# A change to a kernel

A Trainium2 kernel in raw Bass. Each change is traced through the code before it is run; then its result is given, and at the end why.

## The inputs

The reference program's inputs, by name, type and shape:

~~~text
x: float32 [64, 128, 256]
ctx_1024: float32 [64, 128, 256]
L0_xattn_W_q: float32 [256, 256]
L0_xattn_b_q: float32 [256]
L0_xattn_W_k: float32 [256, 256]
L0_xattn_b_k: float32 [256]
L0_xattn_W_v: float32 [256, 256]
L0_xattn_b_v: float32 [256]
L0_xattn_W_out: float32 [256, 256]
L0_xattn_b_out: float32 [256]
L0_ffn_W1: float32 [8, 256, 1024]
L0_ffn_b1: float32 [8, 1024]
L0_ffn_W2: float32 [8, 512, 256]
L0_ffn_b2: float32 [8, 256]
L0_ffn_Wr: float32 [256, 8]
L0_ffn_br: float32 [8]
~~~

## The kernel

This version passes the check below. Parts that the changes do not touch are left out, as marked.

~~~python
import math
from contextlib import ExitStack
import concourse.bass as bass
from concourse import mybir
F32 = mybir.dt.float32
F32R = mybir.dt.float32r
BF16 = mybir.dt.bfloat16
I32 = mybir.dt.int32
U32 = mybir.dt.uint32
ALU = mybir.AluOpType
ACT = mybir.ActivationFunctionType
AX_X = mybir.AxisListType.X
P = 128
D = 256
KC = D // P
H = 16
DH = D // H
E = 8
TOPK = 2
F = 512
FC = F // P
EPS = 1e-5
SCALE = DH ** -0.5
GB = 4
LB = 8
HC = 4
NCH = H // HC
ROW = 272
TOK, GATE = D, D + 1
EB = 2 * P
ET = EB // P
C_ID, C_TRI, C_ONE, C_I8, C_BASE, C_THR, C_BLK, C_T8, C_P, C_PAR, C_END = 0, 128, 256, 384, 392, 400, 464, 608, 672, 673, 675
C_BQ, C_BK, C_BV, C_WR, C_ALL = 675, 677, 679, 681, 700
DT = 32
LG, RK, CN = D, D + 32, D + 96
# ... lines 36 to 56 stand in the diff
        return t * per + (per if done is None else done)
    def groups(t, per=1):
        return (t // GB + 1) * per
    def pairs(t, per=1):
        return (t // 2 + 1) * per
# ... lines 62 to 80 stand in the diff
        def sb(name, shape, dt):
            return ctx.enter_context(nc.sbuf_tensor(name, shape, dt))
        def overlaid(name, first, second):
            pair, need = [], 0
            for tiles in (first, second):
                with ExitStack() as part:
                    pair.append([part.enter_context(nc.sbuf_tensor(*tile)) for tile in tiles])
                need = max(need, sum(math.prod(shape[1:]) for _, shape, _ in tiles))
            sb(name, [P, need], F32)
            return pair
        bank = [ctx.enter_context(nc.psum_tensor(f"bank{i}", [P, 512], F32)) for i in range(8)]
        (w_in, x_in, c_in, xn, t_hi, t_lo, w_hi3, w_lo3), (w2l, w2h, xh, xl, yg) = overlaid(
            "inputs_then_w2",
            [("w_in", [P, 4, KC, D], F32), ("x_in", [P, LB, D], F32), ("ctx_T", [P, 2, KC, GB * P], F32), ("xn", [P, LB, D], F32),
             ("t_hi", [P, 2, 4, GB * P], F32R), ("t_lo", [P, 2, 4, GB * P], F32R),
             ("w_hi", [P, 3, KC, D], F32R), ("w_lo", [P, 3, KC, D], F32R)],
            [("w2_lo", [P, E * FC * D], F32R), ("w2_hi", [P, E * FC * D], F32R),
             ("block_T_hi", [P, 2, KC, EB], F32R), ("block_T_lo", [P, 2, KC, EB], F32R), ("y_gated", [P, 2, ET, D], F32)])
        (qT0, qT1, kT, va, pT, nmr), (w1r1, w1h1, w1l1, ah, al, sa, ac, b2g) = overlaid(
            "heads_then_blocks",
            [("q_T0", [P, 3, GB * P], F32), ("q_T1", [P, 2, GB * P], F32), ("k_T_by_parity", [P, 2, KC, 2, GB * P], F32),
             ("v_ones", [P, LB, H, 32], F32), ("probs_T", [P, NCH, 512], F32), ("minus_max_rows", [P, 2, HC * P], BF16)],
# ... lines 103 to 114 stand in the diff
        s_carry = sem("carry_added")
        bke = sb("bk_by_parity", [P, KC, 2], F32)
# ... lines 117 to 128 left out
        nm1 = sb("ln1_minus_mean", [P, 2], F32)
        nb1 = sb("ln1_shift", [P, 2, 2], F32)
# ... lines 131 to 144 stand in the diff
        ve2 = sb("ln2_var_eps", [P, 1], F32)
# ... lines 146 to 153 stand in the diff
        ixf = sb("top_idx_f", [P, GB, TOPK], F32)
        oh = sb("onehot", [P, GB, TOPK, E], F32)
# ... lines 156 to 184 left out
        s_top = sem("top_vals_done"); s_ix = sem("top_idx_done"); s_ixf = sem("top_idx_f_done"); s_oh = sem("onehot_done")
        s_mask = sem("mask_done"); s_gd = sem("gate_diff_done"); s_ge = sem("gate_exp_done")
        s_gden = sem("gate_den_done"); s_g1 = sem("gate1_done"); s_g2 = sem("gate2_done"); s_gg = sem("gates_oh_done")
        s_rk = sem("rank_done"); s_tp = sem("rank_read"); s_dsel = sem("dest_sel_done"); s_dstf = sem("dest_f_done")
        s_route = sem("routing_done"); s_zero = sem("v_zeroed"); s_zro = sem("zeros_set"); s_ones = sem("ones_set"); s_sc = sem("rows_scattered"); s_free = sem("row_buffers_free")
        b1r = sb("b1_rows", [E * 2 * FC, P], F32)
# ... lines 191 to 208 stand in the diff
        w1h0 = sb("w1_hi0", [P, KC, 2 * F], F32R)
        w1l0 = sb("w1_lo0", [P, KC, 2 * F], F32R)
        w1r, w1h, w1l = (w1r0, w1r1), (w1h0, w1h1), (w1l0, w1l1)
# ... lines 212 to 217 stand in the diff
        s_w2 = [sem(f"w2_expert{e}_loaded") for e in range(E)]; s_w2h = sem("w2_hi_done"); s_w2l = sem("w2_lo_done"); s_w2lp = sem("w2_lo_by_pool")
        s_pad = sem("idle_rows_ready"); s_pd = sem("idle_rows_stored")
        s_ld = [sem(f"block_loaded{k}") for k in range(2)]
        s_w1 = [[sem(f"block_w1_part{c}_loaded{k}") for c in range(KC)] for k in range(2)]; s_w1h = sem("block_w1_hi"); s_w1l = sem("block_w1_lo")
        s_meta = sem("block_meta_read"); s_bT = sem("block_T_done"); s_bh = sem("block_hi_done"); s_bl = sem("block_lo_done")
# ... lines 223 to 228 stand in the diff
            def load_x(t):
                if real(t - LB):
                    sp.wait_ge(s_xn, count(t - LB))
                sp.dma_start(x_in[:, t % LB, :], x[t]).then_inc(s_ldx[t % LB], 16)
# ... lines 233 to 249 left out
            def slot(t):
                if real(t - 3):
                    sp.wait_ge(s_x2, count(t - 3))
                    sp.dma_start(out[(t - 3) * P:(t - 2) * P, :], x2[:, (t - 3) % 2, :]).then_inc(s_x2d[(t - 3) % 2], 16)
                if real(t - 1):
                    if real(t - 3):
                        sp.wait_ge(s_xb, count(t - 3))
                    sp.dma_start(xres[:, (t - 1) % 2, :], x[t - 1]).then_inc(s_ldr[(t - 1) % 2], 16)
                if real(t + 14):
                    load_x(t + 14)
                if t % GB == 0 and real(t + 3 * GB):
                    load_c(t // GB + 3)
                if real(t):
                    sp.wait_ge(s_mT, count(t))
                    for part in range(2):
# ... lines 265 to 271 stand in the diff
                sp.dma_start(xb[:, u % 2], xs[bass.ds(r, EB), :].rearrange("(t p) c -> p t c", p=P)).then_inc(s_ld[u % 2], 16)
            def load_w1(i, u):
                e = sp.value_load(tab[0:1, 0, bass.ds(blk(i, u), 1)], min_val=0, max_val=E - 1)
                for c in range(KC):
                    if has(i, u - 2):
                        sp.wait_ge(s_w1h, upto(i, u - 2, KC, c + 1))
# ... lines 278 to 299 stand in the diff
                    sp.wait_ge(s_free, EARLY)
                    load_rows(0, 0)
                    load_rows(0, 1)
                if t == NB:
                    sp.wait_ge(s_pv, count(NB - 1, NCH))
                    load_w1(0, 1)
            before()
            for t in range(NB + 1):
                slot(t)
                prepare(t)
# ... lines 310 to 316 stand in the diff
            def split3(dst, a_hi, a_lo, b_hi, b_lo):
                n = len(a_hi)
                for c in range(n):
                    mm(dst, a_hi[c], b_hi[c], start=(c == 0), stop=False)
                    mm(dst, a_hi[c], b_lo[c], start=False, stop=False)
                    last = mm(dst, a_lo[c], b_hi[c], start=False, stop=(c == n - 1))
                return last
            def to_T(t, bk):
                pe.wait_ge(s_xn, count(t))
                for c in range(KC):
                    last = nc.tensor.transpose(bk[:, c * P:(c + 1) * P], xn[:, t % LB, c * P:(c + 1) * P], ident)
# ... lines 328 to 452 left out
            def slot(t):
# ... lines 454 to 494 left out
                if real(t - 1):
                    pv(t - 1, 2)
# ... lines 497 to 509 stand in the diff
                    at = side * F + (HM * half + m) * P
                    dst = bk[:, m * EB:(m + 1) * EB]
                    for c in range(KC):
                        mm(dst, w1h[k][:, c, at:at + P], xh[:, k, c, :], start=(c == 0), stop=False)
                        mm(dst, w1h[k][:, c, at:at + P], xl[:, k, c, :], start=False, stop=False)
                        last = mm(dst, w1l[k][:, c, at:at + P], xh[:, k, c, :], start=False, stop=(c == KC - 1))
                return last
# ... lines 517 to 523 stand in the diff
                        h, l = (a[:, u % 2, c, t * P:(t + 1) * P] for a in (ah, al))
                        at = e * (FC * D) + c * D
                        mm(dst, h, w2h[:, bass.ds(at, D)], start=(c == 0), stop=False)
                        mm(dst, h, w2l[:, bass.ds(at, D)], start=False, stop=False)
                        last = mm(dst, l, w2h[:, bass.ds(at, D)], start=False, stop=(c == FC - 1))
# ... lines 529 to 539 stand in the diff
                    pe.wait_ge(s_ac, upto(i, u - 1, FC, HM * (half + 1)))
# ... lines 541 to 559 stand in the diff
                if t == 56:
                    pe.wait_ge(s_b1l, 16)
                    pe.wait_ge(s_xl, NB)
                    nc.tensor.transpose(bank[6][:, 0:E * 2 * FC], b1r[:], ident[0:E * 2 * FC, 0:E * 2 * FC]).then_inc(s_b1t, 1)
# ... lines 564 to 566 left out
            for k in range(GB + 1):
                if k == 0:
# ... lines 569 to 576 stand in the diff
                q, par = t % GB, (t // GB) % 2
# ... lines 578 to 586 left out
            def qk_out(g, o, bk):
# ... lines 588 to 593 left out
                if o < 2:
                    dst = qT0[:, g % 3, :] if o == 0 else qT1[:, g % 2, :]
# ... lines 596 to 712 left out
            def x_hi(i, u):
                act.wait_ge(s_bT, upto(i, u))
                if has(i, u - 2):
                    act.wait_ge(s_g, upto(i, u - 2, 2))
                nc.scalar.activation(xh[:, u % 2].rearrange("p c n -> p (c n)"), bank[5][:, :], ACT.Copy).then_inc(s_bh, 1)
            def silu(i, u, half):
                act.wait_ge(s_a, upto(i, u, 2, half + 1))
                act.wait_ge(s_meta, upto(i, u))
                for m in range(HM):
# ... lines 722 to 724 left out
                    nc.scalar.activation(sa[:, c, :], bank[2 * half][:, m * EB:(m + 1) * EB], ACT.Silu,
                                         bias=b1c[:, u % 2, c:c + 1]).then_inc(s_sa, 1)
            def gated_bias(i, u):
# ... lines 728 to 733 left out
                for t in range(ET):
                    nc.scalar.activation(b2g[:, u % 2, t, :], b2r[:, bass.ds(e * D, D)], ACT.Copy,
                                         scale=gt[:, u % U, t:t + 1]).then_inc(s_bg, 1)
            def act_hi(i, u, half):
                act.wait_ge(s_ac, upto(i, u, FC, HM * (half + 1)))
                if has(i, u - 2):
# ... lines 740 to 745 stand in the diff
                silu(0, 0, 1)
                x_hi(0, 1)
# ... lines 748 to 751 left out
            def expert_slot(i, u):
                if has(i, u + 1):
                    w1_hi(i, u + 1)
                silu(i, u, 0)
# ... lines 756 to 762 stand in the diff
                if 56 <= t < 60:
# ... lines 764 to 766 left out
                    for e in range(2 * (t - 56), 2 * (t - 55)):
                        act.dma_start(w2l[:, e * FC * D:(e + 1) * FC * D].bitcast(F32).rearrange("p (c n) -> p c n", c=FC),
# ... lines 769 to 776 stand in the diff
                prepare(t)
            slot(NB + 1)
# ... lines 779 to 782 left out
            for k in range(GB + 1, GB + 3):
                expert_slot(k // U, k % U)
            act.wait_ge(s_prow, 1)
# ... lines 786 to 792 stand in the diff
            def ln1_stats(t):
# ... lines 794 to 1070 left out
            def meta(i, u):
                dve.wait_ge(s_ld[u % 2], upto2(i, u))
                if has(i, u - U):
                    dve.wait_ge(s_add, upto(i, u - U, 16 * ET))
                V.tensor_copy(tk[:, u % U, :], xb[:, u % 2, :, TOK].bitcast(I32))
                e = dve.value_load(tab[0:1, 0, bass.ds(blk(i, u), 1)], min_val=0, max_val=E - 1)
                for t in range(ET):
                    V.tensor_copy(gt[:, u % U, t:t + 1], xb[:, u % 2, t, bass.ds(e + GATE, 1)])
                V.tensor_copy(b1c[:, u % 2, :], b1T[:, bass.ds(e * (2 * FC), 2 * FC)]).then_inc(s_meta, 1)
            def x_lo(i, u):
                dve.wait_ge(s_bh, upto(i, u))
                V.tensor_tensor(xl[:, u % 2].rearrange("p c n -> p (c n)"), bank[5][:, :],
                                xh[:, u % 2].rearrange("p c n -> p (c n)").bitcast(F32), ALU.subtract).then_inc(s_bl, 1)
            def mult(i, u, half):
# ... lines 1085 to 1097 left out
            def gate(i, u):
                dve.wait_ge(s_meta, upto(i, u))
                dve.wait_ge(s_bg, upto(i, u, ET))
                if has(i, u - 2):
                    dve.wait_ge(s_add, upto(i, u - 2, 16 * ET))
                for t in range(ET):
# ... lines 1104 to 1109 stand in the diff
                ins.then_inc(s_t, 1)
# ... lines 1111 to 1120 stand in the diff
                step(V.tensor_tensor(scr, consts[:, C_T8:C_T8 + E * E].rearrange("p (e k) -> p e k", e=E),
                                     src.rearrange("p (o k) -> p o k", o=1).to_broadcast([P, E, E]), ALU.mult))
# ... lines 1123 to 1181 stand in the diff
                last_routing(between)
                w1_lo(0, 1)
# ... lines 1184 to 1186 left out
                act_lo(0, 0, 1)
            def expert_slot(i, u, between=None):
# ... lines 1189 to 1204 stand in the diff
                    early_blocks()
                if t == 55:
# ... lines 1207 to 1229 left out
            last_sums(NB + 1)
            first_slot(NB + 1)
# ... lines 1232 to 1242 stand in the diff
            def rstd(s_ve, s_pr, s_done, n, ve, mean, half, minus, rstd, shift):
                pool.wait_ge(s_ve, n)
                G.tensor_tensor(minus, zero[:, 0:half], mean, ALU.subtract).then_inc(s_pr, 1)
                G.tensor_tensor(rstd, ve, mhalf[:, 0:half], ALU.pow).then_inc(s_pr, 1)
# ... lines 1247 to 1260 left out
            def scatter(t):
                for k in range(TOPK):
                    G.indirect_dma_start(out=xs[:, :],
                                         out_offset=bass.IndirectOffsetOnAxis(
# ... lines 1265 to 1286 left out
            def slot(t):
# ... lines 1288 to 1307 left out
                if real(t - 2):
# ... lines 1309 to 1311 left out
                    G.tensor_tensor(cl[:], cT[:], ch[:].bitcast(F32), ALU.subtract).then_inc(s_cl, 1)
                if t % 2 == 1 and real(t + 11):
                    rstd1(t + 11)
# ... lines 1315 to 1326 stand in the diff
                    at = (2 * e + half) * FC * D // 2
                    sl = slice(at, at + FC * D // 2)
                    G.tensor_tensor(w2l[:, sl], w2l[:, sl].bitcast(F32), w2h[:, sl].bitcast(F32), ALU.subtract).then_inc(s_w2lp, 1)
# ... lines 1330 to 1342 left out
            for b in range(NB - GB, NB):
                k = GB - 1 + b - (NB - GB)
# ... lines 1345 to 1358 stand in the diff
    c[:, C_TRI:C_TRI + P] = r[:, None] < r[None, :]
# ... lines 1360 to 1366 stand in the diff
    c[:, C_P] = r
# ... lines 1368 to 1370 left out
def kernel(**inputs):
# ... lines 1372 to 1375 left out
    arrays, args = {}, []
    NB = inputs["x"].shape[0]
    full = {n: _np.asarray(inputs[n]) for n in inputs}
    by_pair = _np.arange(D).reshape(NCH, KC, 2 * DH).transpose(1, 0, 2).reshape(-1)
    for n in ("L0_xattn_W_q", "L0_xattn_W_k", "L0_xattn_b_q", "L0_xattn_b_k"):
        full[n] = full[n][by_pair]
# ... lines 1382 to 1388 left out
    laid["constants"] = _np.concatenate([shape_constants(NB), *columns, router, spare], axis=1)
# ... lines 1390 to 1396 stand in the diff
~~~

## The check

Each version is built for the chip and then run in the instruction-level simulator with its race detector on. The run must end, and the outputs must be finite and agree with the reference within bounds. A version can fail by a data race, a semaphore race, a deadlock, NaN or inf, wrong values, a read of memory that it has not written, or a refusal by the build. The simulator fills memory that was never written with NaN and refuses most reads of bytes that still belong to an earlier tile. The race detector takes semaphore waits and drains, with what follows from them, as order. Queue order serves between TensorE's matmuls and transposes, except in the row-tile case below; on another engine it does not order a compute instruction's write after an earlier compute instruction's read, whatever the distance. It also counts as data races, when nothing orders them, two engines on one PSUM bank and 32-partition quadrant, reads included; two matmuls from different row tiles of one tiling mode into one bank and quadrant; and two Pool instructions in which different Q7 cores both read or both write the same 16 partitions, the cores being counted from each operand's start partition. A wait on an engine's compute instruction covers its earlier compute instructions. Most reads of SBUF or PSUM bytes last written under another tensor's name are refused, padding included.

## Change 1, to the kernel above

~~~diff
--- before.py
+++ after.py
@@ -36,21 +36,23 @@
 M = 16
 def sizes(NB):
     T = NB * P
-    REG = T + EB
-    NBLK = (T * TOPK + E * (EB - 1)) // EB
-    return T, REG, NBLK
+    REG = T + P
+    NF = T * TOPK // EB - (E - 1)
+    NH = (T * TOPK - NF * EB + E * (P - 1)) // P
+    return T, REG, NF, NH
 def moe_layer(nc, x, ctxT, wqT, wkT, wvT, woT, bo, w1, b1, w2, b2, br, cst, out):
     NB = x.shape[0]
-    T, REG, NT = sizes(NB)
+    T, REG, NF, NH = sizes(NB)
     NI = NB // LB
     U = 4
-    NTURN = -(-NT // U)
-    NTH = T // EB
+    TURN0, LAST = M // U, NF // U
+    NTH = T // EB + 1
     HM = FC // 2
     EARLY = NB * 3 // 4
     assert NB % LB == 0 and NI >= 3 and M % U == 0 and EARLY % GB == 0
     assert (EARLY * P * TOPK - E * (EB - 1)) // EB >= M
-    xs = nc.dram_tensor("routed_rows", (E * REG + EB, ROW), F32, kind="Internal").ap()
+    assert NF == LAST * U + 1 and NH == 2 * (LAST - TURN0) + 1
+    xs = nc.dram_tensor("routed_rows", (E * REG + P, ROW), F32, kind="Internal").ap()
     def real(t):
         return 0 <= t < NB
     def count(t, per=1, done=None):
@@ -62,19 +64,44 @@
     def blk(i, u):
         return i * U + u
     def has(i, u):
-        return not isinstance(i, int) or 0 <= i * U + u < NT
+        return not isinstance(i, int) or 0 <= i * U + u < NF
     def upto(i, u, per=1, done=None):
         return i * (U * per) + (u * per + (per if done is None else done))
     def upto2(i, u):
         return i * (U // 2 * 16) + (u // 2 + 1) * 16
-    def turns(eng, slot, begun):
+    def half_behind(i, u):
+        if isinstance(i, int) and blk(i, u) < M:
+            return None
+        if isinstance(i, int) and i == LAST:
+            return 0
+        return u // 2 if u % 2 == 1 else None
+    def half_ahead(i, u):
+        if isinstance(i, int) and blk(i, u) <= M:
+            return None
+        return u // 2 - 1 if u % 2 == 0 else None
+    def block_ahead(i, w):
+        return 0 if isinstance(i, int) and i == LAST and w == 0 else 2 * w + 1
+    def half(i, w):
+        return i * 2 + (w - 2 * TURN0)
+    def has_half(i, w):
+        return not isinstance(i, int) or half(i, w) >= 0
+    def half_upto(i, w, per=1, done=None):
+        return i * (2 * per) + ((w - 2 * TURN0) * per + (per if done is None else done))
+    def turn(slot, half_slot, i):
+        for w in range(2):
+            slot(i, 2 * w)
+            slot(i, 2 * w + 1)
+            half_slot(i, w)
+    def turns(eng, slot, half_slot, begun, unrolled=0):
         for b in range(begun, M):
             slot(b // U, b % U)
-        with eng.Fori(M // U, NTURN - 1) as i:
-            for u in range(U):
-                slot(i, u)
-        for u in range(NT - U * (NTURN - 1)):
-            slot(NTURN - 1, u)
+        turn(slot, half_slot, TURN0)
+        with eng.Fori(TURN0 + 1, LAST - unrolled) as i:
+            turn(slot, half_slot, i)
+        for i in range(LAST - unrolled, LAST):
+            turn(slot, half_slot, i)
+        slot(LAST, 0)
+        half_slot(LAST, 0)
     with ExitStack() as ctx:
         def sem(name):
             return ctx.enter_context(nc.semaphore(name))
@@ -103,12 +130,18 @@
             [("w1_raw1", [P, KC, 2 * F], F32), ("w1_hi1", [P, KC, 2 * F], F32R), ("w1_lo1", [P, KC, 2 * F], F32R),
              ("act_hi", [P, 2, FC, EB], F32R), ("act_lo", [P, 2, FC, EB], F32R), ("silu_a", [P, FC, EB], F32),
              ("act", [P, FC, EB], F32), ("block_b2_gated", [P, 2, ET, D], F32)])
+        (xr, ct, cn, cT, ch, cl, nT, wo_hi, wo_lo, xrb), (hw1, hxb, hxT, hsa, hac, hah, hal, hb2, hyg) = overlaid(
+            "rows_then_halves",
+            [("rows", [P, LB, ROW], F32), ("ctx_by_token", [P, NCH, P // DT, DT], F32), ("ctx_norm", [P, KC, P // DT, 2, DH], F32),
+             ("ctx_norm_T", [P, KC, P], F32), ("ctxT_hi", [P, KC, P], F32R), ("ctxT_lo", [P, KC, P], F32R),
+             ("xn2_T", [P, KC, P], F32), ("w_out_hi", [P, KC, D], F32R), ("w_out_lo", [P, KC, D], F32R), ("x_res_bo", [P, 2, D], F32)],
+            [("half_w1", [P, KC, 2 * F], F32), ("half_rows", [P, ROW], F32), ("half_T", [P, KC, P], F32),
+             ("half_silu_a", [P, FC, P], F32), ("half_act", [P, FC, P], F32), ("half_act_hi", [P, FC, P], F32R),
+             ("half_act_lo", [P, FC, P], F32R), ("half_b2_gated", [P, D], F32), ("half_y_gated", [P, D], F32)])
         consts = sb("consts", [P, C_ALL], F32)
         cm = sb("routed_before", [P, GB + 1, E], BF16)
         ones_bf = sb("ones_bf", [P, P], BF16)
         ident = consts[:, C_ID:C_ID + P]
-        wo_hi = sb("w_out_hi", [P, KC, D], F32R)
-        wo_lo = sb("w_out_lo", [P, KC, D], F32R)
         w_hi = [w_hi3[:, n] for n in range(3)] + [wo_hi[:]]
         w_lo = [w_lo3[:, n] for n in range(3)] + [wo_lo[:]]
         s_const = sem("const_loaded")
@@ -131,14 +164,8 @@
         mx = sb("row_max", [P, 2, H], F32)
         nm = sb("minus_max", [P, 2, H], BF16)
         nmT = sb("minus_max_T", [2 * H, 2, P], BF16)
-        ct = sb("ctx_by_token", [P, NCH, P // DT, DT], F32)
         rs = sb("recip_sum", [P, NCH, P // DT], F32)
-        cn = sb("ctx_norm", [P, KC, P // DT, 2, DH], F32)
-        cT = sb("ctx_norm_T", [P, KC, P], F32)
-        ch = sb("ctxT_hi", [P, KC, P], F32R)
-        cl = sb("ctxT_lo", [P, KC, P], F32R)
         xres = sb("x_res", [P, 2, D], F32)
-        xrb = sb("x_res_bo", [P, 2, D], F32)
         x2 = sb("x2", [P, 2, D], F32)
         st2 = sb("ln2_stats", [P, 6], F32)
         mv2 = sb("ln2_mean_var", [P, 2, 2], F32)
@@ -146,8 +173,6 @@
         rs2 = sb("ln2_rstd", [P, 2], F32)
         nm2 = sb("ln2_minus_mean", [P, 2], F32)
         nb2 = sb("ln2_shift", [P, 2], F32)
-        xr = sb("rows", [P, LB, ROW], F32)
-        nT = sb("xn2_T", [P, KC, P], F32)
         lg = sb("logits", [P, LB, E], F32)
         mx8 = sb("top_vals", [P, GB, 8], F32)
         ix8 = sb("top_idx", [P, GB, 8], U32)
@@ -191,18 +216,21 @@
         b1T = sb("b1_columns", [P, E * 2 * FC], F32)
         b1c = sb("block_b1", [P, 2, 2 * FC], F32)
         b2r = sb("b2_rows", [P, E * D], F32)
-        scratch = sb("table_scratch", [P, (E + 2) * NT], F32)
+        scratch = sb("table_scratch", [P, (E + 2) * NF], F32)
         cnt = sb("counts", [P, E], F32)
         nbk = sb("blocks_of", [P, E], F32)
         incl = sb("blocks_upto", [P, E], F32)
         flat = scratch[0:1, :]
         full = sb("full_blocks_of", [P, E], F32)
         part = sb("early_blocks_of", [P, E + 1], F32)
+        taken = sb("full_blocks_upto_halves", [P, E + 1], F32)
+        rest = sb("rows_in_halves", [P, E], F32)
         skip = sb("rows_skipped", [P, E], F32)
         from0 = sb("early_rows_of_first", [P, 1], F32)
-        pad_t = sb("idle_rows", [P, ET, ROW], F32)
+        pad_t = sb("idle_rows", [P, ROW], F32)
         pad = pad_t[:]
-        tab = sb("tables", [1, 2, NT], I32)
+        tab = sb("tables", [1, 2, NF], I32)
+        htab = sb("half_tables", [1, 2, NH], I32)
         prow = sb("idle_at", [1, E], I32)
         prf = sb("idle_at_f", [1, E], F32)
         w1r0 = sb("w1_raw0", [P, KC, 2 * F], F32)
@@ -212,6 +240,9 @@
         xb = sb("block_rows", [P, 2, ET, ROW], F32)
         tk = sb("block_tokens", [P, U, ET], I32)
         gt = sb("block_gates", [P, U, ET], F32)
+        htk = sb("half_tokens", [P, 2], I32)
+        hgt = sb("half_gates", [P, 2], F32)
+        hb1 = sb("half_b1", [P, 2, 2 * FC], F32)
         s_cnt = sem("counts_summed"); s_cr = sem("counts_read"); s_padz = sem("idle_zeroed"); s_dum = sem("spare_rows_stored"); s_t = sem("table_step"); s_tab = sem("tables_done"); s_prow = sem("idle_rows_placed")
         s_b2 = sem("b2_rows_loaded"); s_bg = sem("block_b2_gated")
         s_b1l = sem("b1_rows_loaded"); s_b1t = sem("b1_transposed"); s_b1 = sem("b1_columns_copied")
@@ -223,6 +254,9 @@
         s_a = sem("up_a_done"); s_g = sem("up_g_done"); s_sa = sem("silu_done"); s_ac = sem("act_done")
         s_ah = sem("act_hi_done"); s_al = sem("act_lo_done"); s_y = sem("down_done"); s_yg = sem("y_gated_done")
         s_add = sem("rows_added"); s_turn = sem("add_turns")
+        s_hld = sem("half_loaded"); s_hw1 = sem("half_w1_loaded"); s_hmeta = sem("half_meta_read"); s_hT = sem("half_T_done"); s_hx = sem("half_T_copied")
+        s_ha = sem("half_up_a_done"); s_hg = sem("half_up_g_done"); s_hsa = sem("half_silu_done"); s_hac = sem("half_act_done"); s_hah = sem("half_act_hi_done")
+        s_hal = sem("half_act_lo_done"); s_hbg = sem("half_b2_gated_done"); s_hy = sem("half_down_done"); s_hyg = sem("half_y_gated_done"); s_hadd = sem("half_rows_added")
         block = ctx.enter_context(nc.Block())
         @block.sync
         def _(sp):
@@ -265,7 +299,7 @@
                         sp.dma_start(nmr[part:part + 97:32, t % 2, :],
                                      nmT[H * part:H * (part + 1), t % 2, :]).then_inc(s_mrow[t % 2], 16)
             def load_rows(i, u):
-                r = sp.value_load(tab[0:1, 1, bass.ds(blk(i, u), 1)], min_val=0, max_val=E * REG)
+                r = sp.value_load(tab[0:1, 1, bass.ds(blk(i, u), 1)], min_val=0, max_val=E * REG - EB)
                 if has(i, u - 2):
                     sp.wait_ge(s_bT, upto(i, u - 2))
                     sp.wait_ge(s_meta, upto(i, u - 2))
@@ -278,22 +312,44 @@
                         sp.wait_ge(s_w1l, upto(i, u - 2, KC, c + 1))
                     sp.dma_start(w1r[u % 2][:, c, :], w1.rearrange("e k n -> (e k) n")[bass.ds(e * D + c * P, P), :]
                                  ).then_inc(s_w1[u % 2][c], 16)
+            def load_half_rows(i, w):
+                if isinstance(i, int) and half(i, w) == 0:
+                    sp.wait_ge(s_tab, 3)
+                r = sp.value_load(htab[0:1, 1, bass.ds(half(i, w), 1)], min_val=0, max_val=E * REG)
+                if has_half(i, w - 1):
+                    sp.wait_ge(s_hT, half_upto(i, w - 1))
+                    sp.wait_ge(s_hmeta, half_upto(i, w - 1))
+                sp.dma_start(hxb[:], xs[bass.ds(r, P), :]).then_inc(s_hld, 16)
+            def load_half_w1(i, w):
+                e = sp.value_load(htab[0:1, 0, bass.ds(half(i, w), 1)], min_val=0, max_val=E - 1)
+                if has_half(i, w - 1):
+                    sp.wait_ge(s_hg, half_upto(i, w - 1))
+                for c in range(KC):
+                    sp.dma_start(hw1[:, c, :], w1.rearrange("e k n -> (e k) n")[bass.ds(e * D + c * P, P), :]).then_inc(s_hw1, 16)
             def expert_slot(i, u):
                 if has(i, u + 2):
                     if isinstance(i, int) and blk(i, u + 2) == M:
                         sp.wait_ge(s_tab, 2)
                         sp.wait_ge(s_sc, 16 * TOPK * NB)
                         sp.wait_ge(s_pd, 16 * E)
+                h = u // 2 if u % 2 == 0 and not (isinstance(i, int) and i < TURN0) else None
+                if h is not None:
+                    load_half_rows(i, h)
+                if has(i, u + 2):
                     load_w1(i, u + 2)
                     load_rows(i, u + 2)
+                if h is not None:
+                    load_half_w1(i, h)
+            def half_slot(i, w):
+                pass
             def prepare(t):
                 if t == 50:
                     sp.dma_start(b1r[:], b1.rearrange("e (m p) -> (e m) p", p=P)).then_inc(s_b1l, 16)
                     sp.dma_start(b2r[:], b2.rearrange("e n -> (e n)").rearrange("(o n) -> o n", o=1).to_broadcast([P, E * D])).then_inc(s_b2, 16)
                 if t == 60:
                     sp.wait_ge(s_pad, 1)
-                    sp.dma_start(xs[E * REG:E * REG + EB, :].rearrange("(t p) c -> p t c", p=P), pad).then_inc(s_dum, 16)
-                    sp.dma_start(out[T:T + EB, :].rearrange("(t p) c -> p t c", p=P), pad[:, :, 0:D]).then_inc(s_dum, 16)
+                    sp.dma_start(xs[E * REG:E * REG + P, :], pad).then_inc(s_dum, 16)
+                    sp.dma_start(out[T:T + P, :], pad[:, 0:D]).then_inc(s_dum, 16)
                     sp.wait_ge(s_tab, 1)
                     load_w1(0, 0)
                 if t == 62:
@@ -310,7 +366,7 @@
             for k in range(GB + 1):
                 slot(NB + 1 + k)
                 expert_slot(k // U, k % U)
-            turns(sp, expert_slot, GB + 1)
+            turns(sp, expert_slot, half_slot, GB + 1, unrolled=1)
         @block.tensor
         def _(pe):
             mm = nc.tensor.matmul
@@ -497,13 +553,21 @@
                     pv(t - 1, 3)
             def rows_T(i, u):
                 pe.wait_ge(s_ld[u % 2], upto2(i, u))
-                if has(i, u - 1):
+                if half_ahead(i, u) is not None:
+                    pe.wait_ge(s_hx, half_upto(i, half_ahead(i, u)))
+                elif has(i, u - 1):
                     pe.wait_ge(s_bl, upto(i, u - 1))
                 for c in range(KC):
                     for t in range(ET):
                         last = nc.tensor.transpose(bank[5][:, c * EB + t * P:c * EB + (t + 1) * P],
                                                    xb[:, u % 2, t, c * P:(c + 1) * P], ident)
                 last.then_inc(s_bT, 1)
+            def half_rows_T(i, w):
+                pe.wait_ge(s_hld, half_upto(i, w, 16))
+                pe.wait_ge(s_bl, upto(i, block_ahead(i, w)))
+                for c in range(KC):
+                    last = nc.tensor.transpose(bank[5][:, c * P:(c + 1) * P], hxb[:, c * P:(c + 1) * P], ident)
+                last.then_inc(s_hT, 1)
             def up(i, u, bk, half, side):
                 k = u % 2
                 for m in range(HM):
@@ -517,7 +581,9 @@
             def down(i, u, e):
                 pe.wait_ge(s_al, upto(i, u, 2))
                 for t in range(ET):
-                    if has(i, u - 1):
+                    if t == 0 and half_ahead(i, u) is not None:
+                        pe.wait_ge(s_hyg, half_upto(i, half_ahead(i, u)))
+                    elif has(i, u - 1):
                         pe.wait_ge(s_yg, upto(i, u - 1, ET, t + 1))
                     dst = bank[6 + t][:, 0:D]
                     for c in range(FC):
@@ -529,11 +595,45 @@
                     last.then_inc(s_y, 1)
             def expert(i, u):
                 return pe.value_load(tab[0:1, 0, bass.ds(blk(i, u), 1)], min_val=0, max_val=E - 1)
+            def half_expert(i, w):
+                return pe.value_load(htab[0:1, 0, bass.ds(half(i, w), 1)], min_val=0, max_val=E - 1)
+            def half_up(dst, side):
+                for m in range(FC):
+                    at = side * F + m * P
+                    for c in range(KC):
+                        last = mm(dst[:, m * P:(m + 1) * P], hw1[:, c, at:at + P], hxT[:, c, :], start=(c == 0), stop=(c == KC - 1))
+                return last
+            def half_down(i, w, e):
+                pe.wait_ge(s_hal, half_upto(i, w))
+                pe.wait_ge(s_yg, upto(i, block_ahead(i, w), ET, 1))
+                dst = bank[6][:, 0:D]
+                for c in range(FC):
+                    at = e * (FC * D) + c * D
+                    mm(dst, hah[:, c, :], w2h[:, bass.ds(at, D)], start=(c == 0), stop=False)
+                    mm(dst, hah[:, c, :], w2l[:, bass.ds(at, D)], start=False, stop=False)
+                    last = mm(dst, hal[:, c, :], w2h[:, bass.ds(at, D)], start=False, stop=(c == FC - 1))
+                last.then_inc(s_hy, 1)
+            def half_slot(i, w):
+                u = block_ahead(i, w)
+                pe.wait_ge(s_hx, half_upto(i, w))
+                pe.wait_ge(s_hw1, half_upto(i, w, 16 * KC))
+                pe.wait_ge(s_sa, upto(i, u, FC, HM))
+                half_up(bank[0], 0).then_inc(s_ha, 1)
+                if has(i, u + 1):
+                    rows_T(i, u + 1)
+                if has_half(i, w - 1):
+                    pe.wait_ge(s_hac, half_upto(i, w - 1, FC))
+                else:
+                    pe.wait_ge(s_cr, 2)
+                half_up(bank[4], 1).then_inc(s_hg, 1)
+                down(i, u, expert(i, u))
             def up_half(i, u, half):
                 if half == 0:
                     pe.wait_ge(s_bl, upto(i, u))
                     pe.wait_ge(s_w1l, upto(i, u, KC))
-                if has(i, u - 1):
+                if half == 0 and half_ahead(i, u) is not None:
+                    pe.wait_ge(s_hsa, half_upto(i, half_ahead(i, u), FC))
+                elif has(i, u - 1):
                     pe.wait_ge(s_sa, upto(i, u - 1, FC, HM * (half + 1)))
                 up(i, u, bank[2 * half], half, 0).then_inc(s_a, 1)
                 if has(i, u - 1):
@@ -541,19 +641,21 @@
                 up(i, u, bank[2 * half + 1], half, 1).then_inc(s_g, 1)
             def expert_slot(i, u, between=None):
                 up_half(i, u, 0)
-                if has(i, u + 1):
+                if half_behind(i, u) is not None:
+                    half_rows_T(i, half_behind(i, u))
+                elif has(i, u + 1):
                     rows_T(i, u + 1)
                 if between is not None:
                     ranks_and_logits(between)
                 up_half(i, u, 1)
-                if has(i, u - 1):
+                if half_ahead(i, u) is not None:
+                    half_down(i, half_ahead(i, u), half_expert(i, half_ahead(i, u)))
+                elif has(i, u - 1):
                     if isinstance(i, int) and blk(i, u) == 1:
                         pe.wait_ge(s_w2l, E // 2)
                         pe.wait_ge(s_w2lp, E)
                         pe.wait_ge(s_x2, NB)
                     down(i, u - 1, expert(i, u - 1))
-            def last(i, u):
-                down(i, u - 1, expert(i, u - 1))
             before()
             for t in range(NB + 1):
                 slot(t)
@@ -569,8 +671,8 @@
                     keep_warm(8)
                 squares_and_out(NB + 1 + k)
                 expert_slot(k // U, k % U, NB + 1 + k)
-            turns(pe, expert_slot, GB + 1)
-            last(NTURN - 1, NT - U * (NTURN - 1))
+            turns(pe, expert_slot, half_slot, GB + 1)
+            half_down(LAST, 0, half_expert(LAST, 0))
         @block.scalar
         def _(act):
             def xT_hi(t, bk):
@@ -740,6 +842,37 @@
                     act.wait_ge(s_y, upto(i, u - 2, ET))
                 sl = slice(HM * half, HM * (half + 1))
                 nc.scalar.activation(ah[:, u % 2, sl, :], ac[:, sl, :], ACT.Copy).then_inc(s_ah, 1)
+            def half_x(i, w):
+                act.wait_ge(s_hT, half_upto(i, w))
+                if has_half(i, w - 1):
+                    act.wait_ge(s_hg, half_upto(i, w - 1))
+                nc.scalar.activation(hxT[:].rearrange("p c n -> p (c n)"), bank[5][:, 0:D], ACT.Copy).then_inc(s_hx, 1)
+            def half_silu(i, w):
+                act.wait_ge(s_ha, half_upto(i, w))
+                act.wait_ge(s_hmeta, half_upto(i, w))
+                for c in range(FC):
+                    if has_half(i, w - 1):
+                        act.wait_ge(s_hac, half_upto(i, w - 1, FC, c + 1))
+                    nc.scalar.activation(hsa[:, c, :], bank[0][:, c * P:(c + 1) * P], ACT.Silu,
+                                         bias=hb1[:, w % 2, c:c + 1]).then_inc(s_hsa, 1)
+            def half_bias(i, w):
+                act.wait_ge(s_hmeta, half_upto(i, w))
+                e = act.value_load(htab[0:1, 0, bass.ds(half(i, w), 1)], min_val=0, max_val=E - 1)
+                if has_half(i, w - 1):
+                    act.wait_ge(s_hyg, half_upto(i, w - 1))
+                nc.scalar.activation(hb2[:], b2r[:, bass.ds(e * D, D)], ACT.Copy, scale=hgt[:, w % 2:w % 2 + 1]).then_inc(s_hbg, 1)
+            def half_act_hi(i, w):
+                act.wait_ge(s_hac, half_upto(i, w, FC))
+                if has_half(i, w - 1):
+                    act.wait_ge(s_hy, half_upto(i, w - 1))
+                nc.scalar.activation(hah[:], hac[:], ACT.Copy).then_inc(s_hah, 1)
+            def half_slot(i, w):
+                u = block_ahead(i, w)
+                half_silu(i, w)
+                if has(i, u + 1):
+                    x_hi(i, u + 1)
+                half_bias(i, w)
+                half_act_hi(i, w)
             def first_slot():
                 silu(0, 0, 0)
                 w1_hi(0, 1)
@@ -756,7 +889,9 @@
                 act_hi(i, u, 0)
                 gated_bias(i, u)
                 silu(i, u, 1)
-                if has(i, u + 1):
+                if half_behind(i, u) is not None:
+                    half_x(i, half_behind(i, u))
+                elif has(i, u + 1):
                     x_hi(i, u + 1)
                 act_hi(i, u, 1)
             def prepare(t):
@@ -769,8 +904,8 @@
                                       w2[e].rearrange("(c p) n -> p c n", p=P)).then_inc(s_w2[e], 16)
             def idle_rows(experts):
                 for e in experts:
-                    r = act.value_load(prow[0:1, e:e + 1], min_val=0, max_val=E * REG - EB)
-                    act.dma_start(xs[bass.ds(r, EB), :].rearrange("(t p) c -> p t c", p=P), pad).then_inc(s_pd, 16)
+                    r = act.value_load(prow[0:1, e:e + 1], min_val=0, max_val=E * REG - P)
+                    act.dma_start(xs[bass.ds(r, P), :], pad).then_inc(s_pd, 16)
             before()
             for t in range(NB + 1):
                 slot(t)
@@ -786,7 +921,7 @@
             for k in range(GB + 3, GB + 3 + E // 2):
                 expert_slot(k // U, k % U)
                 idle_rows(range(2 * (k - GB - 3), 2 * (k - GB - 2)))
-            turns(act, expert_slot, GB + 3 + E // 2)
+            turns(act, expert_slot, half_slot, GB + 3 + E // 2)
         @block.vector
         def _(dve):
             V = nc.vector
@@ -1104,6 +1239,41 @@
                     dve.wait_ge(s_y, upto(i, u, ET, t + 1))
                     V.scalar_tensor_tensor(yg[:, u % 2, t, :], bank[6 + t][:, 0:D], gt[:, u % U, t:t + 1],
                                            b2g[:, u % 2, t, :], ALU.mult, ALU.add).then_inc(s_yg, 1)
+            def half_meta(i, w):
+                dve.wait_ge(s_hld, half_upto(i, w, 16))
+                if has_half(i, w - 2):
+                    dve.wait_ge(s_hadd, half_upto(i, w - 2, 16))
+                k = w % 2
+                V.tensor_copy(htk[:, k:k + 1], hxb[:, TOK:TOK + 1].bitcast(I32))
+                e = dve.value_load(htab[0:1, 0, bass.ds(half(i, w), 1)], min_val=0, max_val=E - 1)
+                V.tensor_copy(hgt[:, k:k + 1], hxb[:, bass.ds(e + GATE, 1)])
+                V.tensor_copy(hb1[:, k, :], b1T[:, bass.ds(e * (2 * FC), 2 * FC)]).then_inc(s_hmeta, 1)
+            def half_mult(i, w):
+                dve.wait_ge(s_hg, half_upto(i, w))
+                if has_half(i, w - 1):
+                    dve.wait_ge(s_hah, half_upto(i, w - 1))
+                for c in range(FC):
+                    dve.wait_ge(s_hsa, half_upto(i, w, FC, c + 1))
+                    V.scalar_tensor_tensor(hac[:, c, :], bank[4][:, c * P:(c + 1) * P], hb1[:, w % 2, FC + c:FC + c + 1],
+                                           hsa[:, c, :], ALU.add, ALU.mult).then_inc(s_hac, 1)
+            def half_act_lo(i, w):
+                dve.wait_ge(s_hah, half_upto(i, w))
+                V.tensor_tensor(hal[:], hac[:], hah[:].bitcast(F32), ALU.subtract).then_inc(s_hal, 1)
+            def half_gate(i, w):
+                dve.wait_ge(s_hmeta, half_upto(i, w))
+                dve.wait_ge(s_hbg, half_upto(i, w))
+                if has_half(i, w - 1):
+                    dve.wait_ge(s_hadd, half_upto(i, w - 1, 16))
+                dve.wait_ge(s_hy, half_upto(i, w))
+                V.scalar_tensor_tensor(hyg[:], bank[6][:, 0:D], hgt[:, w % 2:w % 2 + 1], hb2[:], ALU.mult, ALU.add).then_inc(s_hyg, 1)
+            def half_slot(i, w):
+                u = block_ahead(i, w)
+                if has(i, u + 1):
+                    meta(i, u + 1)
+                    x_lo(i, u + 1)
+                half_mult(i, w)
+                half_act_lo(i, w)
+                gate(i, u)
             steps = [0]
             def step(ins):
                 steps[0] += 1
@@ -1111,10 +1281,10 @@
                 dve.wait_ge(s_t, steps[0])
             def over_blocks(ap, n):
                 return ap.rearrange("p (o e) -> p o e", o=1).to_broadcast([1, n, E])
-            def thresholds(op):
+            def thresholds(op, rows):
                 scr = scratch[:, 0:E * NTH].rearrange("p (e k) -> p e k", e=E)
                 step(V.tensor_tensor(scr, consts[:, C_THR:C_THR + NTH].rearrange("p (o k) -> p o k", o=1).to_broadcast([P, E, NTH]),
-                                     cnt[:].rearrange("p (e o) -> p e o", o=1).to_broadcast([P, E, NTH]), op))
+                                     rows[:].rearrange("p (e o) -> p e o", o=1).to_broadcast([P, E, NTH]), op))
                 return scr
             def sums_upto(dst, src):
                 scr = scratch[:, 0:E * E].rearrange("p (e k) -> p e k", e=E)
@@ -1123,59 +1293,80 @@
                 step(V.tensor_reduce(dst, scr, AX_X, ALU.add))
             def owners(n):
                 scr = flat[:, 0:n * E].rearrange("p (b e) -> p b e", e=E)
-                ej = flat[:, E * NT:E * NT + n]
+                ej = flat[:, E * NF:E * NF + n]
                 step(V.tensor_tensor(scr, consts[0:1, C_BLK:C_BLK + n].rearrange("p (b o) -> p b o", o=1).to_broadcast([1, n, E]),
                                      over_blocks(incl[0:1, :], n), ALU.is_ge))
                 step(V.tensor_reduce(ej, scr, AX_X, ALU.add))
-            def starts(n, at, shift):
+            def starts(n, rows, first, owner, start):
                 scr = flat[:, 0:n * E].rearrange("p (b e) -> p b e", e=E)
-                ej, st = (flat[:, (E + k) * NT:(E + k) * NT + n] for k in range(2))
+                ej, st = (flat[:, (E + k) * NF:(E + k) * NF + n] for k in range(2))
                 step(V.tensor_tensor(scr, scr, over_blocks(skip[0:1, :], n), ALU.mult))
                 step(V.tensor_reduce(st, scr, AX_X, ALU.add))
-                step(V.scalar_tensor_tensor(st, consts[0:1, C_BLK:C_BLK + n], float(EB), st, ALU.mult, ALU.add))
-                if shift:
-                    step(V.tensor_scalar(st, st, from0[0:1, :], None, ALU.add))
-                step(V.tensor_scalar(tab[:, 1, at:at + n], st, float(E * REG), None, ALU.min))
-                step(V.tensor_scalar(tab[:, 0, at:at + n], ej, float(E - 1), None, ALU.min))
+                step(V.scalar_tensor_tensor(st, consts[0:1, C_BLK:C_BLK + n], float(rows), st, ALU.mult, ALU.add))
+                if first is not None:
+                    step(V.tensor_scalar(st, st, first, None, ALU.add))
+                step(V.tensor_scalar(start, st, float(E * REG), None, ALU.min))
+                step(V.tensor_scalar(owner, ej, float(E - 1), None, ALU.min))
+            def shares(dst, blocks, n):
+                step(V.tensor_tensor(skip[:], incl[:], blocks, ALU.subtract))
+                step(V.tensor_scalar(skip[:], skip[:], -1.0, float(n), ALU.mult, ALU.add))
+                step(V.scalar_tensor_tensor(dst, skip[:], 0.0, blocks, ALU.max, ALU.min))
+            def full_blocks(dst):
+                step(V.tensor_reduce(dst, thresholds(ALU.is_le, cnt), AX_X, ALU.add))
+                step(V.tensor_scalar(dst, dst, -1.0, None, ALU.add))
             def early_blocks():
-                step(V.tensor_reduce(full[:], thresholds(ALU.is_le), AX_X, ALU.add))
-                step(V.tensor_scalar(full[:], full[:], -1.0, None, ALU.add))
+                full_blocks(full[:])
                 sums_upto(incl[:], full[:])
             def early_shares():
-                step(V.tensor_tensor(skip[:], incl[:], full[:], ALU.subtract))
-                step(V.tensor_scalar(skip[:], skip[:], -1.0, float(M), ALU.mult, ALU.add))
                 step(V.memset(part[:, E:E + 1], 0.0))
-                step(V.scalar_tensor_tensor(part[:, 0:E], skip[:], 0.0, full[:], ALU.max, ALU.min))
+                shares(part[:, 0:E], full[:], M)
                 step(V.tensor_scalar(from0[:], part[:, 0:1], float(EB), None, ALU.mult))
                 sums_upto(incl[:], part[:, 0:E])
             def early_owners():
                 step(V.tensor_scalar(skip[:], part[:, 0:E], -float(EB), float(REG), ALU.mult, ALU.add))
                 owners(M)
             def early_starts():
-                starts(M, 0, False)
+                starts(M, EB, None, tab[:, 0, 0:M], tab[:, 1, 0:M])
                 dve.sem_inc(s_tab, 1)
             def late_counts():
                 step(V.tensor_tensor(prf[:], cnt[0:1, :], consts[0:1, C_BASE:C_BASE + E], ALU.add))
                 step(V.tensor_copy(prow[:], prf[:]))
                 dve.sem_inc(s_prow, 1)
-                step(V.tensor_reduce(nbk[:], thresholds(ALU.is_lt), AX_X, ALU.add))
-                step(V.tensor_tensor(nbk[:], nbk[:], part[:, 0:E], ALU.subtract))
+                full_blocks(full[:])
+                step(V.tensor_tensor(full[:], full[:], part[:, 0:E], ALU.subtract))
             def late_shares():
+                sums_upto(incl[:], full[:])
+                shares(nbk[:], full[:], NF - M)
                 sums_upto(incl[:], nbk[:])
+            def late_owners():
                 step(V.tensor_tensor(skip[:], part[:, 1:E + 1], part[:, 0:E], ALU.subtract))
                 step(V.tensor_tensor(skip[:], skip[:], nbk[:], ALU.subtract))
                 step(V.tensor_scalar(skip[:], skip[:], float(EB), float(REG), ALU.mult, ALU.add))
-            def late_owners():
-                owners(NT - M)
+                owners(NF - M)
             def late_starts():
-                starts(NT - M, M, True)
+                starts(NF - M, EB, from0[0:1, :], tab[:, 0, M:NF], tab[:, 1, M:NF])
+                dve.sem_inc(s_tab, 1)
+            def half_counts():
+                step(V.memset(taken[:, E:E + 1], 0.0))
+                step(V.tensor_tensor(taken[:, 0:E], part[:, 0:E], nbk[:], ALU.add))
+                step(V.scalar_tensor_tensor(rest[:], taken[:, 0:E], -float(EB), cnt[:], ALU.mult, ALU.add))
+                step(V.tensor_scalar(rest[:], rest[:], float(EB // P), None, ALU.mult))
+                step(V.tensor_reduce(nbk[:], thresholds(ALU.is_lt, rest), AX_X, ALU.add))
+            def half_shares():
+                sums_upto(incl[:], nbk[:])
+                step(V.tensor_tensor(skip[:], taken[:, 1:E + 1], taken[:, 0:E], ALU.subtract))
+                step(V.scalar_tensor_tensor(skip[:], skip[:], float(EB // P), nbk[:], ALU.mult, ALU.subtract))
+                step(V.tensor_scalar(skip[:], skip[:], float(P), float(REG), ALU.mult, ALU.add))
+                step(V.tensor_scalar(from0[:], taken[:, 0:1], float(EB), None, ALU.mult))
+            def half_owners():
+                owners(NH)
+            def half_starts():
+                starts(NH, P, from0[0:1, :], htab[:, 0, :], htab[:, 1, :])
                 dve.sem_inc(s_tab, 1)
             def idle_tile():
                 V.memset(pad, 0.0).then_inc(s_padz, 1)
                 dve.wait_ge(s_padz, 1)
-                for t in range(ET):
-                    last = V.tensor_scalar(pad[:, t, TOK:TOK + 1].bitcast(I32), consts[:, C_P:C_P + 1], float(T + t * P), None, ALU.add)
-                last.then_inc(s_pad, 1)
+                V.tensor_scalar(pad[:, TOK:TOK + 1].bitcast(I32), consts[:, C_P:C_P + 1], float(T), None, ALU.add).then_inc(s_pad, 1)
             def first_slot(between):
                 mult(0, 0, 0)
                 meta(0, 1)
@@ -1189,16 +1380,20 @@
                 if has(i, u + 1):
                     w1_lo(i, u + 1)
                 mult(i, u, 0)
-                if has(i, u + 1):
+                if half_behind(i, u) is not None:
+                    half_meta(i, half_behind(i, u))
+                elif has(i, u + 1):
                     meta(i, u + 1)
                 if between is not None:
                     last_routing(between)
                 act_lo(i, u, 0)
                 mult(i, u, 1)
-                if has(i, u + 1):
+                if half_behind(i, u) is None and has(i, u + 1):
                     x_lo(i, u + 1)
                 act_lo(i, u, 1)
-                if has(i, u - 1):
+                if half_ahead(i, u) is not None:
+                    half_gate(i, half_ahead(i, u))
+                elif has(i, u - 1):
                     gate(i, u - 1)
             def prepare(t):
                 if t == 54:
@@ -1232,11 +1427,12 @@
             for k in range(1, GB + 1):
                 last_sums(NB + 1 + k)
                 expert_slot(k // U, k % U, NB + 1 + k)
-            for k, late in enumerate((late_counts, late_shares, late_owners, late_starts), GB + 1):
+            for k, late in enumerate((late_counts, late_shares, late_owners, late_starts,
+                                      half_counts, half_shares, half_owners, half_starts), GB + 1):
                 expert_slot(k // U, k % U)
                 late()
-            turns(dve, expert_slot, GB + 5)
-            gate(NTURN - 1, NT - U * (NTURN - 1) - 1)
+            turns(dve, expert_slot, half_slot, GB + 9)
+            half_gate(LAST, 0)
         @block.gpsimd
         def _(pool):
             G = nc.gpsimd
@@ -1315,12 +1511,21 @@
             def expert_slot(i, u):
                 for t in range(ET):
                     pool.wait_ge(s_yg, upto(i, u, ET, t + 1))
-                    if t == 0 and has(i, u - 1):
+                    if t == 0 and half_ahead(i, u) is not None:
+                        pool.wait_ge(s_hadd, half_upto(i, half_ahead(i, u), 16))
+                    elif t == 0 and has(i, u - 1):
                         pool.wait_ge(s_add, upto(i, u - 1, 16 * ET))
                     pool.sem_inc(s_turn, 1)
                     nc.gpsimd.indirect_dma_start(out=out[:, :],
                                                  out_offset=bass.IndirectOffsetOnAxis(ap=tk[:, u % U, t:t + 1], axis=0),
                                                  in_=yg[:, u % 2, t, :], in_offset=None, compute_op=ALU.add).then_inc(s_add, 16)
+            def half_slot(i, w):
+                pool.wait_ge(s_hyg, half_upto(i, w))
+                pool.wait_ge(s_add, upto(i, block_ahead(i, w), 16 * ET))
+                pool.sem_inc(s_turn, 1)
+                nc.gpsimd.indirect_dma_start(out=out[:, :],
+                                             out_offset=bass.IndirectOffsetOnAxis(ap=htk[:, w % 2:w % 2 + 1], axis=0),
+                                             in_=hyg[:], in_offset=None, compute_op=ALU.add).then_inc(s_hadd, 16)
             def w2_lo(e):
                 pool.wait_ge(s_w2h, e + 1)
                 for half in range(2):
@@ -1345,14 +1550,15 @@
                 expert_slot(k // U, k % U)
                 pool.wait_ge(s_route, NB // GB)
                 scatter(b)
-            turns(pool, expert_slot, 2 * GB - 1)
-            pool.wait_ge(s_add, 16 * ET * NT)
+            turns(pool, expert_slot, half_slot, 2 * GB - 1)
+            pool.wait_ge(s_add, 16 * ET * NF)
+            pool.wait_ge(s_hadd, 16 * NH)
 _INS = ["x", "ctx_1024", "L0_xattn_W_q", "L0_xattn_W_k", "L0_xattn_W_v", "L0_xattn_W_out", "L0_xattn_b_out",
         "L0_ffn_W1", "L0_ffn_b1", "L0_ffn_W2", "L0_ffn_b2", "L0_ffn_br"]
 _TRANSPOSED = ("L0_xattn_W_q", "L0_xattn_W_k", "L0_xattn_W_v", "L0_xattn_W_out")
 def shape_constants(NB):
     import numpy as np
-    T, REG, NBLK = sizes(NB)
+    T, REG = sizes(NB)[:2]
     c = np.zeros((P, C_END), np.float32)
     r = np.arange(P)
     c[:, C_ID:C_ID + P] = np.eye(P)
@@ -1360,7 +1566,7 @@
     c[:, C_ONE:C_ONE + P] = 1
     c[:, C_I8:C_I8 + E] = np.arange(E)
     c[:, C_BASE:C_BASE + E] = np.arange(E) * REG
-    c[:, C_THR:C_THR + NB // ET] = np.arange(NB // ET) * EB
+    c[:, C_THR:C_THR + NB // ET + 1] = np.arange(NB // ET + 1) * EB
     c[:, C_BLK:C_BLK + 144] = np.arange(144)
     e = np.arange(E)
     c[:, C_T8:C_T8 + E * E] = (e[None, :] <= e[:, None]).reshape(-1)
@@ -1390,7 +1596,7 @@
     for name, a in laid.items():
         arrays[f"in_{name}"] = a
         args.append(nc.dram_tensor(f"in_{name}", a.shape, mybir.dt.from_np(a.dtype), kind="ExternalInput").ap())
-    args.append(nc.dram_tensor("out_rows", (NB * P + EB, D), F32, kind="ExternalOutput").ap())
+    args.append(nc.dram_tensor("out_rows", (NB * P + P, D), F32, kind="ExternalOutput").ap())
     moe_layer(nc, *args)
     r = _run(nc, [arrays], core_ids=[0])
     return r.results[0]["out_rows"][:NB * P].reshape(NB, P, D)
~~~

### Trace

1. Hunks in order.
- `sizes`: `REG = T + P`, new NF and NH.
- New helpers `half_behind`, `half_ahead`, `block_ahead`, `half_upto`, `turn`.
- New overlay `rows_then_halves`: rows, ctx tiles, xn2_T, w_out and x_res_bo under nine half tiles.
- Small buffers taken, rest, htab, htk, hgt, hb1. `pad_t` shrinks to one tile. 15 semaphores are added.
- SP: half rows and half w1 loads.
- PE: half transposes (bank 5), up (banks 0 and 4), down (bank 6).
- ACT, DVE and Pool: the half stages.
- DVE: table arithmetic for whole blocks, then halves.
- Constants and `out_rows` are resized.

2. Counts. The phases at t = 50 to 62 suggest NB = 64. Then T = 8192, NF = 64-7 = 57, LAST = 14, and 57 = 14*4+1 holds. NH = (16384-14592+1016)//128 = 21 = 2*(14-4)+1. Eight remainders total at most 2040 and, being a multiple of 256, at most 1792, so at least 57 whole blocks always exist. Halves needed are at most (1792+8*127)//128 = 21.

3. Do the tables address correctly? One expert holds at most 8192 rows. NTH = 33 thresholds reach 8192, and `is_le` minus 1 gives 32. `C_THR` has 64 places. A half start sums `REG + 128*(2*(taken[e+1]-taken[e]) - nbk[e])` over earlier experts plus `from0 = 256*taken[0]`, giving e*REG + 256*taken[e] + 128*(j - earlier halves). Past the last half all eight skips telescope with `taken[E] = 0`, giving at least 8*REG, clipped to the spare rows. `nbk` is reused only after `taken` has read it. Scratch is 10*57 = 570; the largest user below E*NF is 456, and thresholds take 264. Each operation is a `step` with its own wait.

4. Unwritten DRAM? Whole blocks read only filled rows. A half reads at most 127 rows past the count, and the idle store covers 128 at `cnt + e*REG`, ending by (e+1)*REG. Token numbers T..T+127 fit `out_rows`. The spare store's semaphore `s_dum` has its wait in left-out lines, so nothing is claimed about where.

5. Overlay. First layout: rows 0..2176, ct to 2688, cn 2944, cT 3200, ch 3456, cl 3712, nT 3968, wo_hi 4480, wo_lo 4992, xrb 5504. Second: hw1 0..2048, hxb 2320, hxT 2576, hsa 3088, hac 3600, hah 4112, hal 4624, hb2 4880, hyg 5136 (fp32 words). Can hxb land on live rows? The first load is SP slot (4,0), which follows slot (3,2) with `sp.wait_ge(s_sc, 16 * TOPK * NB)`. All scatters have landed, and each follows its routing, logits, xn2_T and output projection. Every half tile is written whole under its own name before its first read. Added buffers total about 80 words, while scratch and idle rows shrink by more.

6. First trip, i = 4. `half_ahead(4,0)` is None because blk = 16 <= M, so block 16 waits as before and PE does `down(3,3)`. Slot (4,1) has half_behind 0. `half_rows_T` waits `s_hld` >= 16 and `s_bl` of block 17, closing bank 5 against `x_lo`. SP waited `s_tab` 3; DVE posts it at k = 12, long before.

7. PSUM banks. Bank 0: `half_up` waits `s_sa(i,u,FC,HM)`; the next block waits `s_hsa(...,FC)`. Bank 4: `s_hac` of the previous half, or `s_cr` 2 first; earlier DVE work there is also behind the `s_bl` wait. Bank 5: the next rows_T waits `s_hx`, and the half has no lo read. Bank 6: `half_down` waits `s_yg` tile 0 of the block before; the next even block's tile 0 waits `s_hyg`, and tile 1 on bank 7 waits `s_yg(u-1)` in full. PSUM collisions count by bank and quadrant (the Trainium skill, "PSUM — Partial Sum Buffer"); every pair here is separated by a semaphore.

8. DVE writes after its own reads. `half_mult(w)` rewrites hac, read by `half_act_lo(w-1)`; its explicit wait is only `s_hah(w-1)`. Is the low read ordered? It waits `s_hg(w)`, posted by PE after `half_down(w-1)`, which waited `s_hal(w-1)`. Closed. hal's rewrite waits `s_hah(w)`, and ACT waited `s_hy(w-1)`. hb1, hgt and htk have two slots; `half_meta(w)` waits `s_hadd(w-2)`, which lies behind every reader. `half_mult` gets hb1 through `s_hsa`, since ACT waited `s_hmeta`.

9. Single buffers. hxb reload waits `s_hT` and `s_hmeta` of w-1; hw1 reload waits `s_hg(w-1)`; hxT waits `s_hg(w-1)`; hb2 waits `s_hyg(w-1)`; hyg waits `s_hadd(w-1)`. Two DMAs share `s_hw1`, but PE waits the full 32 per half and the next pair starts only after `s_hg`, so no early count can serve.

10. Deadlock, middle trip i = 8. SP slot (8,0) waits `s_hT` of half 7, posted in PE slot (7,3), whose block came from SP slot (7,1). `load_rows(8,2)` waits `s_bT(8,0)`, issued in PE half_slot(7,1). That slot needs hw1 of half 7 from SP slot (7,2), itself waiting `s_hg` of half 6 from PE half_slot(7,0), which needs only block (7,2) from SP slot (7,0). No cycle. In half_slot, ACT runs half_silu, x_hi, half_bias, half_act_hi; DVE runs meta, x_lo, half_mult, half_act_lo, gate. x_lo needs x_hi, then half_mult needs `s_hg`, and `gate(i,u)` needs `down(i,u)`, which PE issues last. These agree.

11. Last trip. Compute engines loop i = 5..13; at (13,3) block 56 = (13,4) exists. SP unrolls i = 13, where `has(13,5)` is false for 57. Slot (14,0) does half_down(14,-1), table index 19; half_slot(14,0) has no next block and does `down(14,0)`. Half 20 ends with `half_down(LAST,0)` and `half_gate(LAST,0)`. Totals are 57 blocks and 21 halves, matching Pool's final waits.

12. Adds into out. An odd block's add precedes the half; the half waits all of `s_add` through its block, and the next even block waits `s_hadd`. Tokens within one block are distinct. The skill's DMA page asks for such waits between accumulating DMAs ("DMA: Bandwidth & Descriptors").

13. Legality. `half_up` uses F32 with F32; `half_down` uses F32R with F32R, `hah` and `hal` being written by ACT and DVE. Outputs fill at most 512 columns. The parameter name `half` shadows the helper only in functions that do not call it among printed lines. The totals of semaphores and registers cannot be formed from the printed lines.

14. Weighing. No printed line gives a fault. The riskiest new access is the rewrite of hac, closed by `pe.wait_ge(s_hal, half_upto(i, w))` in `half_down` ahead of the next `s_hg`; next is hxb over rows, closed by the `s_sc` wait. The forecast is a pass, with residual risk in unseen lines and builder limits.

Verdict before the run: it passes the check (chance of passing: 79 in 100).

### Result

The version passed the check. It also gave the right result on a Trainium2 chip.

## Why change 1 passed

A near version deadlocked:

~~~text
DeadlockException: Deadlock detected!
simulate(): machine quiescent with 6 timeline(s) still parked — deadlock:
  Core 0: PE waits for DVE, DVE waits for PE.
  The program has branches, so an instruction said to be still to come may never run.
  Core 0: PE is stuck at I-23978 (FusedRegOps, just before kernel.py:612): y_gated_done (Sem238) is 112 and must be >= 113. DVE I-21650 (TensorScalarPtr, kernel.py:1240) would add 1, but comes 9 instructions after I-21633, where DVE is stuck; 1 more instruction would add to it.
[cut]
~~~

From that version to this one:

~~~diff
--- before.py
+++ after.py
@@ -81,5 +81,5 @@
         return u // 2 - 1 if u % 2 == 0 else None
     def block_ahead(i, w):
-        return 0 if isinstance(i, int) and i == LAST else 2 * w + 1
+        return 0 if isinstance(i, int) and i == LAST and w == 0 else 2 * w + 1
     def half(i, w):
         return i * 2 + (w - 2 * TURN0)
~~~

The easiest place to break is the first slot of the last turn. There `half_ahead(14, 0)` is 0//2 - 1 = -1, so PE calls `half_down(i, half_ahead(i, u), ...)` for half 28 + (-1 - 8) = 19, named from turn 14 although its block ahead is 55, in turn 13. The line `return 0 if isinstance(i, int) and i == LAST and w == 0 else 2 * w + 1` gives -1, so `pe.wait_ge(s_yg, upto(i, block_ahead(i, w), ET, 1))` asks for 112 - 2 + 1 = 111. That is tile 0 of block 55, as `upto(13, 3, 2, 1)` also gives.

The near version lacks `and w == 0`, so it returns 0 there and asks for 112 + 1 = 113, tile 0 of block 56. The message shows this: `y_gated_done` is 112 and must be >= 113. The 113th increment is in `gate(14, 0)`, which DVE issues in `half_slot`, after `half_gate(14, -1)` in its expert slot. DVE is likely stuck on `s_hy` in that `half_gate`, an increment that PE makes only at the end of the blocked `half_down`. Each waits for the other. The rule is plain counting from the code: a wait may not need an increment queued behind its own result.

The trace in hindsight. The forecast was right, but no step computed the deciding count. Step 11 reached `half_down(14,-1)` with the right index 19 and did not evaluate its `s_yg` wait, 111; step 7 described that wait in general only.

Step 3 is false in "the largest user below E*NF is 456": the largest is `owners(NF - M)`, 41 * 8 = 328 words; 456 is where the owner row begins. Step 10 is false in "which needs only block (7,2) from SP slot (7,0)": before `s_hg` the PE `half_slot(7,0)` also waits `s_hx`, `s_hw1` of half 6, `s_sa` and `s_hac`. Those still close without a cycle.

Step 2 took NB = 64 by inference, and 113 = 14*8 + 1 fits it. The pass settles step 13's doubt about semaphores and registers, and the chip run was right.

To carry over. When a pipelined loop is given a peeled last turn, evaluate each index helper at the carried-over index (here w = -1) as well as at 0, and check that each wait's number is reached by increments issued before the result it blocks.
